# A change to a kernel

A Trainium2 kernel in raw Bass. Each change is traced through the code before it is run; then its result is given, and at the end why.

## The inputs

From the reference program:

~~~python
kernel_name = 'mk_adj_preln_d1_adj_r2_d63544'
_drawn_inputs = setup_inputs
def setup_inputs(seed: int=0):
    np.random.seed(seed)
    _w = jnp.asarray
    def _rec_inputs():
        import jax
        import jax.numpy as jnp
        _gk = jax.random.key(seed)
        x = -0.0001538 + 1 * jax.random.normal(jax.random.fold_in(_gk, 1), (128, 128, 384), jnp.float32)
        _a = jax.random.bernoulli(jax.random.fold_in(_gk, 2), 0.03125, (128, 128, 128))
        _a = jnp.logical_or(_a, jnp.swapaxes(_a, -1, -2))
        _a = jnp.logical_or(_a, jnp.eye(128, dtype=bool))
        adj = _a
        return (x, adj)
    x, adj = _rec_inputs()
    def _L0_gnn_setup():
        import jax, jax.numpy as jnp
        import numpy as np
        B, S, H = (4, 1024, 384)
        NUM_HEADS = 6
        HEAD_SIZE = H // NUM_HEADS
        NEG = -9000000000000000.0
        def _heads(x):
            b, s, _ = x.shape
            return x.reshape(b, s, NUM_HEADS, HEAD_SIZE).transpose(0, 2, 1, 3)
        key = jax.random.key(seed)
        ks = jax.random.split(key, 10)
        seq_inputs = jax.random.normal(ks[0], (B, S, H), dtype=jnp.float32)
        gm = jax.random.randint(ks[1], (B, S, S), 0, 2) > 0
        graph_mask = gm | jnp.eye(S, dtype=bool)[None]
        sc = 1.0 / np.sqrt(H)
        Wq = jax.random.normal(ks[2], (H, H), dtype=jnp.float32) * sc
        bq = jnp.zeros((H,), dtype=jnp.float32)
        Wk = jax.random.normal(ks[3], (H, H), dtype=jnp.float32) * sc
        bk = jnp.zeros((H,), dtype=jnp.float32)
        Wv = jax.random.normal(ks[4], (H, H), dtype=jnp.float32) * sc
        bv = jnp.zeros((H,), dtype=jnp.float32)
        Wf = jax.random.normal(ks[5], (H, H), dtype=jnp.float32) * sc
        bf = jnp.zeros((H,), dtype=jnp.float32)
        return {'seq_inputs': seq_inputs, 'Wq': Wq, 'bq': bq, 'Wk': Wk, 'bk': bk, 'Wv': Wv, 'bv': bv, 'Wf': Wf, 'bf': bf, 'graph_mask': graph_mask}
    _L0_gnn_all = _L0_gnn_setup()
    _L0_gnn_in = {k: v for k, v in _L0_gnn_all.items() if k in ('Wq', 'bq', 'Wk', 'bk', 'Wv', 'bv', 'Wf', 'bf')}
    del _L0_gnn_all
    return {'x': x, 'adj': adj, 'L0_gnn_Wq': _L0_gnn_in['Wq'], 'L0_gnn_bq': _L0_gnn_in['bq'], 'L0_gnn_Wk': _L0_gnn_in['Wk'], 'L0_gnn_bk': _L0_gnn_in['bk'], 'L0_gnn_Wv': _L0_gnn_in['Wv'], 'L0_gnn_bv': _L0_gnn_in['bv'], 'L0_gnn_Wf': _L0_gnn_in['Wf'], 'L0_gnn_bf': _L0_gnn_in['bf']}
def setup_inputs(seed=0):
    import zlib
    import numpy as np
    out = dict(_drawn_inputs(seed))
    spreads = {'L0_gnn_bq': (0.0, 0.784),
     'L0_gnn_bk': (0.0, 0.8),
     'L0_gnn_bv': (0.0, 0.1),
     'L0_gnn_bf': (0.0, 0.1)}
    factors = {}
    for name, (base, spread) in spreads.items():
        noise = np.random.default_rng([zlib.crc32(name.encode()), seed]).standard_normal(out[name].shape)
        drawn = base * np.exp(spread * noise) if base else spread * noise
        out[name] = jnp.asarray(drawn.astype(out[name].dtype))
    for name, factor in factors.items():
        out[name] = (out[name] * factor).astype(out[name].dtype)
    return out
~~~

## The kernel

This version passes the check below.

~~~python
from contextlib import ExitStack
import concourse.bass as bass
from concourse import mybir
ALU = mybir.AluOpType
ACT = mybir.ActivationFunctionType
F32 = mybir.dt.float32
F16 = mybir.dt.float16
BF16 = mybir.dt.bfloat16
U8 = mybir.dt.uint8
U32 = mybir.dt.uint32
AX_X = mybir.AxisListType.X
RMAX = bass.bass_isa.ReduceOp.max
P = 128
HEADS = 6
EPS = 1e-5
NEG = -9000000000000000.0
H_UP = 4.0
W_UP = 8.0
UP = H_UP * W_UP
PROJ_AHEAD = 2
TURN_AHEAD = 4
NORM_AHEAD = 5
STATS_AHEAD = 6
MASK_AHEAD = 2
TURN_BEHIND = 1
MIX_BEHIND = 2
OUT_BEHIND = 3
STORE_BEHIND = 6
RING = 16
UNROLL = 4
def gnn_kernel(nc: bass.Bass, x, adj, Wq, bq, Wk, bk, Wv, bv, Wf, bf, out):
    B, S, H = x.shape
    D = H // HEADS
    C = H // P
    PAIR = 2 * S
    V1 = D + 1
    assert S == P and C * P == H and B % UNROLL == 0
    x_pair = x.rearrange("(n a) t h -> n t a h", a=2)
    adj_pair = adj.rearrange("(n a) q k -> n q a k", a=2)
    out_pair = out.rearrange("(n a) t h -> n t a h", a=2)
    with ExitStack() as ctx:
        def sb(name, shape, dt):
            return ctx.enter_context(nc.sbuf_tensor(name, shape, dt))
        def psum(name, shape):
            return ctx.enter_context(nc.psum_tensor(name, shape, F32))
        def sem(name):
            return ctx.enter_context(nc.semaphore(name))
        w_raw = sb("w_raw", [P, 4, C, H], F32)
        w_hi = sb("w_hi", [P, 4, C, H], F16)
        w_lo = sb("w_lo", [P, 4, C, H], F16)
        b_raw = sb("b_raw", [P, 3, C], F32)
        b_up = sb("b_up", [P, 2, C], F32)
        bv_wide = sb("bv_wide", [P, C, P], F32)
        bf_rows = sb("bf_rows", [P, H], F32)
        out_bias = sb("out_bias", [P, H], F32)
        peak = sb("peak", [P, 8], F32)
        peak_all = sb("peak_all", [P, 8], F32)
        size = sb("size", [P, 4], F32)
        pow2 = sb("pow2", [P, 4], F32)
        pow2_inv = sb("pow2_inv", [P, 4], F32)
        w_scale = sb("w_scale", [P, 4], F32)
        consts = sb("consts", [P, 8], F32)
        exponent = sb("exponent", [P, 1], F32)
        score_scale = consts[:, 0:1]
        out_scale = consts[:, 1:2]
        x_in = sb("x_in", [P, 2, 2, H], F32)
        adj_in = sb("adj_in", [P, 2, 2, S], U8)
        stats = sb("stats", [P, 4, 6], F32)
        mean_var = sb("mean_var", [P, 4, 2], F32)
        var_eps = sb("var_eps", [P, 4], F32)
        rstd = sb("rstd", [P, 4], F32)
        above_mean = sb("above_mean", [P, 2, H], F32)
        resid = sb("resid", [P, RING * H], F32)
        mask = sb("mask", [P, 4, C * S], F32)
        h_rows = sb("h_rows", [P, 2, 2, H], F16)
        ht = sb("ht", [P, 2, 2, C, PAIR], F16)
        qk_hi = sb("qk_hi", [P, 2, 2, C, PAIR], F16)
        qk_lo = sb("qk_lo", [P, 2, 2, C, PAIR], F16)
        v_hi = sb("v_hi", [P, 4, HEADS, V1], F16)
        v_lo = sb("v_lo", [P, 4, HEADS, V1], F16)
        masked = sb("masked", [P, 2, C * S], F32)
        neg_max = sb("neg_max", [P, 2, C], F32)
        probs = sb("probs", [P, 2, 2, C, S], F32)
        p_rows = sb("p_rows", [P, 2, 2, HEADS * S], F16)
        pt = sb("pt", [P, 2, 2, 2, C, S], F16)
        inv_sum = sb("inv_sum", [P, HEADS], F32)
        context = sb("context", [P, H], F32)
        c_rows = sb("c_rows", [P, 2, 2, H], F16)
        ct = sb("ct", [P, 2, 2, C, S], F16)
        y_out = sb("y_out", [P, 2, 2, H], F32)
        ps_scores = psum("ps_scores", [P, 2, 512])
        ps_chunk = [psum(f"ps_chunk{i}", [P, 512]) for i in range(C)]
        ps_v = psum("ps_v", [P, 512])
        ps_ctx = psum("ps_ctx", [P, 512])
        ps_y = psum("ps_y", [P, 512])
        scores = ps_scores[:, :, 0:C * S].rearrange("p r (c k) -> p r c k", c=C)
        ctx_sum = ps_ctx[:, 0:HEADS * V1].rearrange("p (h d) -> p h d", h=HEADS)
        s_weights = [sem(f"s_weights{i}") for i in range(4)]
        s_small = sem("s_small")
        s_x = [sem(f"s_x{i}") for i in range(2)]
        s_adj = [sem(f"s_adj{i}") for i in range(2)]
        s_store = [sem(f"s_store{i}") for i in range(2)]
        s_ht = [sem(f"s_ht{i}") for i in range(2)]
        s_pt = [sem(f"s_pt{i}") for i in range(2)]
        s_ct = [sem(f"s_ct{i}") for i in range(2)]
        s_exponent = sem("s_exponent")
        s_peak = sem("s_peak")
        s_peak_all = sem("s_peak_all")
        s_scale = sem("s_scale")
        s_w_hi = sem("s_w_hi")
        s_w_lo = [sem(f"s_w_lo{i}") for i in range(4)]
        s_bv_wide = sem("s_bv_wide")
        s_bvwf = sem("s_bvwf")
        s_out_bias = sem("s_out_bias")
        s_ones = sem("s_ones")
        s_moments = sem("s_moments")
        s_mean_var = sem("s_mean_var")
        s_stats = sem("s_stats")
        s_rstd = sem("s_rstd")
        s_above = sem("s_above")
        s_resid = sem("s_resid")
        s_mask = sem("s_mask")
        s_h_hi = sem("s_h_hi")
        s_h_lo = sem("s_h_lo")
        s_chunk = [sem(f"s_chunk{i}") for i in range(C)]
        s_chunk_hi = [sem(f"s_chunk_hi{i}") for i in range(C)]
        s_chunk_lo = [sem(f"s_chunk_lo{i}") for i in range(C)]
        s_v = sem("s_v")
        s_v_hi = sem("s_v_hi")
        s_v_lo = sem("s_v_lo")
        s_scores = sem("s_scores")
        s_masked = sem("s_masked")
        s_max = sem("s_max")
        s_exp = sem("s_exp")
        s_p_hi = sem("s_p_hi")
        s_p_lo = sem("s_p_lo")
        s_pv = sem("s_pv")
        s_inv = sem("s_inv")
        s_context = sem("s_context")
        s_c_hi = sem("s_c_hi")
        s_c_lo = sem("s_c_lo")
        s_y = sem("s_y")
        s_out = sem("s_out")
        def done(eng, semaphore, k):
            if not isinstance(k, int) or k >= 0:
                eng.wait_ge(semaphore, k + 1)
        def landed(eng, semaphores, m, place, period):
            if not isinstance(m, int) or m >= 0:
                semaphore = semaphores[place * len(semaphores) // period]
                eng.wait_ge(semaphore, (m - place) * (16 // period) + 16)
        def has(g):
            return not isinstance(g, int) or 0 <= g < B
        FIRST = -STATS_AHEAD
        LOOP_FROM, LOOP_TO = 2 * UNROLL, B - 3 * UNROLL
        LAST = B - 2 + STORE_BEHIND
        def first_slots(slot, start, end):
            for g in range(start, end):
                slot(g, g % UNROLL)
        def run_slots(eng, slot, start):
            first_slots(slot, start, LOOP_FROM)
            with eng.Fori(LOOP_FROM, LOOP_TO - UNROLL + 1, UNROLL) as g0:
                for s in range(UNROLL):
                    slot(g0 + s if s else g0, s)
            for g in range(LOOP_TO, LAST + 1):
                slot(g, g % UNROLL)
        def at(s, ahead):
            return (s + ahead) % 4
        def pair_of(s, ahead):
            return at(s, ahead) // 2, at(s, ahead) % 2
        def split_matmuls(o, pairs, start, stop):
            for i, (w, m) in enumerate(pairs):
                last = nc.tensor.matmul(o, w, m, start=start and i == 0, stop=stop and i == len(pairs) - 1)
            return last
        block = ctx.enter_context(nc.Block())
        @block.sync
        def _(sp):
            def load_x(n, parity):
                sp.dma_start(x_in[:, parity, :, :], x_pair[n]).then_inc(s_x[parity], 16)
            def load_adj(n, parity):
                sp.dma_start(adj_in[:, parity, :, :], adj_pair[n]).then_inc(s_adj[parity], 16)
            def after(*stages):
                counts = [(semaphore, k + 1 if isinstance(k, int) else sp.to_reg(k + 1)) for semaphore, k in stages]
                for semaphore, count in counts:
                    if not isinstance(count, int) or count > 0:
                        sp.wait_ge(semaphore, count)
            def turn(to, rows, semaphore):
                sp.nop(nofuse=True)
                sp.dma_start_transpose(to, rows).then_inc(semaphore, 16)
            load_x(0, 0)
            for i, w in ((1, Wk), (3, Wf)):
                sp.dma_start(w_raw[:, i, :, :], w.rearrange("(c p) n -> p c n", p=P)).then_inc(s_weights[i], 16)
            load_x(1, 1)
            for n in range(2):
                load_adj(n, n)
            def slot(g, s):
                m = g + TURN_AHEAD
                if has(m):
                    parity, a = pair_of(s, TURN_AHEAD)
                    after((s_h_lo, m), (s_chunk[C - 1], m - 3 - a))
                    turn(ht[:, parity, :, :, a * S:(a + 1) * S].rearrange("p l c t -> p (l c) t"),
                         h_rows[:, a, :, :].rearrange("p l n -> p (l n)"), s_ht[a])
                m = g - TURN_BEHIND
                if has(m):
                    a = at(s, -TURN_BEHIND) % 2
                    after((s_p_lo, m), (s_pv, m - 2))
                    turn(pt[:, a, :, :, :, :].rearrange("p l r c q -> p (l r c) q"),
                         p_rows[:, a, :, :].rearrange("p l n -> p (l n)"), s_pt[a])
                m = g - MIX_BEHIND
                if has(m):
                    a = at(s, -MIX_BEHIND) % 2
                    after((s_c_lo, m), (s_y, m - 2))
                    turn(ct[:, a, :, :, :].rearrange("p l c t -> p (l c) t"),
                         c_rows[:, a, :, :].rearrange("p l n -> p (l n)"), s_ct[a])
                if s % 2:
                    return
                n = g // 2 if isinstance(g, int) else g >> 1
                if has(g - STORE_BEHIND):
                    parity, _ = pair_of(s, -STORE_BEHIND)
                    done(sp, s_out, g - STORE_BEHIND + 1)
                    sp.dma_start(out_pair[n - STORE_BEHIND // 2], y_out[:, parity, :, :]).then_inc(s_store[parity], 16)
                if has(g + MASK_AHEAD + 4) and has(g + MASK_AHEAD):
                    parity, _ = pair_of(s, MASK_AHEAD)
                    done(sp, s_mask, g + MASK_AHEAD + 1)
                    load_adj(n + MASK_AHEAD // 2 + 2, parity)
                if has(g + NORM_AHEAD + 3) and has(g + NORM_AHEAD - 1):
                    parity, _ = pair_of(s, NORM_AHEAD - 1)
                    done(sp, s_above, g + NORM_AHEAD)
                    done(sp, s_resid, g + NORM_AHEAD)
                    load_x(n + (NORM_AHEAD - 1) // 2 + 2, parity)
            run_slots(sp, slot, FIRST)
            for parity in range(2):
                sp.wait_ge(s_store[parity], 16 * (B // 4))
        @block.gpsimd
        def _(pool):
            nc.gpsimd.memset(exponent[:, :], -0.5).then_inc(s_exponent, 1)
            nc.gpsimd.memset(v_hi[:, :, :, D:V1], 1.0).then_inc(s_ones, 1)
            pool.wait_ge(s_exponent, 1)
            def residual(m, s, ahead):
                parity, a = pair_of(s, ahead)
                place = (m % RING if isinstance(m, int) else m & (RING - 1)) * H
                nc.gpsimd.tensor_tensor(resid[:, bass.ds(place, H)], x_in[:, parity, a, :], out_bias[:, :],
                                        ALU.add).then_inc(s_resid, 1)
            def slot(g, s):
                late = isinstance(g, int) and g < FIRST + 3
                if isinstance(g, int) and g == FIRST + 3:
                    pool.wait_ge(s_out_bias, 1)
                    for m in range(2):
                        residual(m, m, 0)
                p = g - TURN_BEHIND
                if has(p):
                    done(pool, s_p_hi, p)
                    a = at(s, -TURN_BEHIND) % 2
                    nc.gpsimd.tensor_tensor(p_rows[:, a, 1, :], probs[:, a, :, :, :].rearrange("p r c k -> p (r c k)"),
                                            p_rows[:, a, 0, :], ALU.subtract).then_inc(s_p_lo, 1)
                m = g + NORM_AHEAD
                if has(m):
                    i = at(s, NORM_AHEAD)
                    parity, a = pair_of(s, NORM_AHEAD)
                    done(pool, s_stats, m)
                    done(pool, s_h_lo, m - 2)
                    nc.gpsimd.tensor_tensor(rstd[:, i:i + 1], var_eps[:, i:i + 1], exponent[:, :],
                                            ALU.pow).then_inc(s_rstd, 1)
                    nc.gpsimd.tensor_scalar(above_mean[:, a, :], x_in[:, parity, a, :], mean_var[:, i, 0:1],
                                            mean_var[:, i, 0:1], ALU.max, ALU.subtract).then_inc(s_above, 1)
                k = g + MASK_AHEAD
                if has(k):
                    mask_parity, mask_a = pair_of(s, MASK_AHEAD)
                    landed(pool, s_adj, k, at(s, MASK_AHEAD), 4)
                    done(pool, s_masked, k - 4)
                if has(m) and not late:
                    residual(m, s, NORM_AHEAD)
                if has(k):
                    nc.gpsimd.tensor_scalar(mask[:, at(s, MASK_AHEAD), :].rearrange("p (c k) -> p c k", c=C),
                                            adj_in[:, mask_parity, mask_a, :].unsqueeze(1).broadcast_to([P, C, S]),
                                            -NEG, NEG, ALU.mult, ALU.add).then_inc(s_mask, 1)
            first_slots(slot, FIRST, FIRST + 3)
            pool.wait_ge(s_peak, 7)
            nc.gpsimd.partition_all_reduce(peak_all[:, :], peak[:, :], P, RMAX).then_inc(s_peak_all, 1)
            run_slots(pool, slot, FIRST + 3)
        @block.scalar
        def _(act):
            for i, b in enumerate((bq, bk, bv)):
                act.dma_start(b_raw[:, i, :], b.rearrange("(c p) -> p c", p=P),
                              allow_slow_non_contiguous=True).then_inc(s_small, 16)
            act.dma_start(bf_rows[:, :], bf.rearrange("(a n) -> a n", a=1).broadcast_to([P, H])).then_inc(s_small, 16)
            for i, w in ((0, Wq), (2, Wv)):
                act.dma_start(w_raw[:, i, :, :], w.rearrange("(c p) n -> p c n", p=P)).then_inc(s_weights[i], 16)
            act.wait_ge(s_small, 64)
            nc.scalar.copy(bv_wide[:, :, :], b_raw[:, 2, :].unsqueeze(2).broadcast_to([P, C, P])).then_inc(s_bv_wide, 1)
            def slot(g, s):
                k = g + PROJ_AHEAD
                parity, a = pair_of(s, PROJ_AHEAD)
                mix = g - MIX_BEHIND
                m = g + NORM_AHEAD
                def chunk(c):
                    if has(k):
                        done(act, s_chunk[c], k)
                        nc.scalar.activation(qk_hi[:, parity, a, c, :], ps_chunk[c][:, 0:PAIR], ACT.Identity,
                                             bias=b_up[:, a, c:c + 1]).then_inc(s_chunk_hi[c], 1)
                chunk(0)
                if has(mix):
                    done(act, s_context, mix)
                    landed(act, s_ct, mix - 2, at(s, -MIX_BEHIND) % 2, 2)
                    nc.scalar.activation(c_rows[:, at(s, -MIX_BEHIND) % 2, 0, :], context[:, :],
                                         ACT.Copy).then_inc(s_c_hi, 1)
                chunk(1)
                if has(g):
                    done(act, s_max, g)
                    done(act, s_p_lo, g - 2)
                    for r in range(2):
                        for c in range(C):
                            last = nc.scalar.activation(probs[:, s % 2, r, c, :], masked[:, r, c * S:(c + 1) * S],
                                                        ACT.Exp, bias=neg_max[:, r, c:c + 1])
                    last.then_inc(s_exp, 1)
                if has(k):
                    done(act, s_v, k)
                    if isinstance(k, int) and k == 0:
                        act.wait_ge(s_ones, 1)
                    nc.scalar.activation(v_hi[:, at(s, PROJ_AHEAD), :, 0:D],
                                         ps_v[:, 0:H].rearrange("p (h d) -> p h d", h=HEADS),
                                         ACT.Copy).then_inc(s_v_hi, 1)
                chunk(2)
                if has(g):
                    done(act, s_exp, g)
                    landed(act, s_pt, g - 2, s % 2, 2)
                    nc.scalar.activation(p_rows[:, s % 2, 0, :], probs[:, s % 2, :, :, :].rearrange("p r c k -> p (r c k)"),
                                         ACT.Copy).then_inc(s_p_hi, 1)
                if has(m):
                    i = at(s, NORM_AHEAD)
                    done(act, s_above, m)
                    done(act, s_rstd, m)
                    landed(act, s_ht, m - 2, i % 2, 2)
                    nc.scalar.activation(h_rows[:, i % 2, 0, :], above_mean[:, i % 2, :], ACT.Copy,
                                         scale=rstd[:, i:i + 1]).then_inc(s_h_hi, 1)
            first_slots(slot, FIRST, FIRST + 3)
            act.wait_ge(s_scale, 4)
            for i in range(4):
                nc.scalar.activation(w_hi[:, i, :, :], w_raw[:, i, :, :], ACT.Copy,
                                     scale=w_scale[:, i:i + 1]).then_inc(s_w_hi, 1)
            act.wait_ge(s_scale, 6)
            run_slots(act, slot, FIRST + 3)
        @block.vector
        def _(dve):
            def slot(g, s):
                k = g + PROJ_AHEAD
                parity, a = pair_of(s, PROJ_AHEAD)
                mix = g - MIX_BEHIND
                def chunk(c):
                    if has(k):
                        done(dve, s_chunk_hi[c], k)
                        nc.vector.scalar_tensor_tensor(qk_lo[:, parity, a, c, :], ps_chunk[c][:, 0:PAIR],
                                                       b_up[:, a, c:c + 1], qk_hi[:, parity, a, c, :], ALU.add,
                                                       ALU.subtract).then_inc(s_chunk_lo[c], 1)
                h = g + TURN_AHEAD
                if has(h):
                    i = at(s, TURN_AHEAD)
                    done(dve, s_h_hi, h)
                    nc.vector.scalar_tensor_tensor(h_rows[:, i % 2, 1, :], above_mean[:, i % 2, :], rstd[:, i:i + 1],
                                                   h_rows[:, i % 2, 0, :], ALU.mult, ALU.subtract).then_inc(s_h_lo, 1)
                m = g + STATS_AHEAD
                if has(m):
                    i = at(s, STATS_AHEAD)
                    xp, xa = pair_of(s, STATS_AHEAD)
                    landed(dve, s_x, m, i, 4)
                    nc.vector.bn_stats(stats[:, i, :], x_in[:, xp, xa, :]).then_inc(s_moments, 1)
                if has(g):
                    done(dve, s_scores, g)
                    done(dve, s_mask, g)
                    done(dve, s_exp, g - 1)
                    nc.vector.scalar_tensor_tensor(masked[:, :, :], ps_scores[:, :, 0:C * S], score_scale,
                                                   mask[:, at(s, 0), :].unsqueeze(1).broadcast_to([P, 2, C * S]),
                                                   ALU.mult, ALU.add).then_inc(s_masked, 1)
                if has(m):
                    done(dve, s_moments, m)
                    done(dve, s_above, m - 4)
                if has(mix):
                    done(dve, s_pv, mix)
                    nc.vector.reciprocal(inv_sum[:, :], ctx_sum[:, :, D]).then_inc(s_inv, 1)
                    done(dve, s_c_lo, mix - 1)
                    done(dve, s_inv, mix)
                    nc.vector.tensor_tensor(context[:, :].rearrange("p (h d) -> p h d", h=HEADS), ctx_sum[:, :, 0:D],
                                            inv_sum[:, :].unsqueeze(2).broadcast_to([P, HEADS, D]),
                                            ALU.mult).then_inc(s_context, 1)
                if has(m):
                    nc.vector.bn_aggr(mean_var[:, i, :], stats[:, i, :]).then_inc(s_mean_var, 1)
                if has(g):
                    done(dve, s_masked, g)
                    nc.vector.tensor_reduce(neg_max[:, :, :], masked[:, :, :].rearrange("p r (c k) -> p r c k", c=C), AX_X,
                                            ALU.max, negate=True).then_inc(s_max, 1)
                if has(m):
                    done(dve, s_rstd, m - 4)
                    done(dve, s_mean_var, m)
                    nc.vector.tensor_scalar(var_eps[:, i:i + 1], mean_var[:, i, 1:2], H_UP ** -2, EPS * H_UP ** -2,
                                            ALU.mult, ALU.add).then_inc(s_stats, 1)
                chunk(0)
                chunk(1)
                if has(mix):
                    done(dve, s_c_hi, mix)
                    ca = at(s, -MIX_BEHIND) % 2
                    nc.vector.tensor_tensor(c_rows[:, ca, 1, :], context[:, :], c_rows[:, ca, 0, :],
                                            ALU.subtract).then_inc(s_c_lo, 1)
                if has(k):
                    done(dve, s_v_hi, k)
                    vi = at(s, PROJ_AHEAD)
                    nc.vector.tensor_tensor(v_lo[:, vi, :, 0:D],
                                            ps_v[:, 0:H].rearrange("p (h d) -> p h d", h=HEADS),
                                            v_hi[:, vi, :, 0:D], ALU.subtract).then_inc(s_v_lo, 1)
                chunk(2)
                y = g - OUT_BEHIND
                if has(y):
                    i = at(s, -OUT_BEHIND)
                    op, oa = pair_of(s, -OUT_BEHIND)
                    done(dve, s_y, y)
                    done(dve, s_resid, y)
                    landed(dve, s_store, y - 4, i, 4)
                    place = (y % RING if isinstance(y, int) else y & (RING - 1)) * H
                    nc.vector.scalar_tensor_tensor(y_out[:, op, oa, :], ps_y[:, 0:H], out_scale,
                                                   resid[:, bass.ds(place, H)], ALU.mult, ALU.add).then_inc(s_out, 1)
            first_slots(slot, FIRST, FIRST + 2)
            nc.vector.memset(peak[:, 6:8], 0.0).then_inc(s_peak, 1)
            dve.wait_ge(s_small, 64)
            nc.vector.tensor_reduce(peak[:, 4:6], b_raw[:, 0:2, :], AX_X, ALU.max,
                                    apply_absolute_value=True).then_inc(s_peak, 1)
            dve.wait_ge(s_peak, 2)
            nc.vector.tensor_scalar(peak[:, 4:6], peak[:, 4:6], 1.0 / P, None, ALU.mult).then_inc(s_peak, 1)
            for i in (1, 0, 3, 2):
                dve.wait_ge(s_weights[i], 16)
                nc.vector.tensor_reduce(peak[:, i:i + 1], w_raw[:, i, :, :].rearrange("p c n -> p (c n)"), AX_X,
                                        ALU.max, apply_absolute_value=True).then_inc(s_peak, 1)
            dve.wait_ge(s_peak_all, 1)
            nc.vector.tensor_tensor(peak_all[:, 0:2], peak_all[:, 0:2], peak_all[:, 4:6], ALU.max).then_inc(s_scale, 1)
            dve.wait_ge(s_scale, 1)
            nc.vector.tensor_scalar(size[:, :], peak_all[:, 0:4], 2.0 ** -30, 2.0 ** 40, ALU.max, ALU.min).then_inc(s_scale, 1)
            dve.wait_ge(s_scale, 2)
            nc.vector.tensor_scalar(pow2[:, :].bitcast(U32), size[:, :].bitcast(U32), 0x7F800000, None,
                                    ALU.bitwise_and).then_inc(s_scale, 1)
            dve.wait_ge(s_scale, 3)
            nc.vector.reciprocal(pow2_inv[:, :], pow2[:, :]).then_inc(s_peak, 1)
            dve.wait_ge(s_peak, 8)
            nc.vector.tensor_scalar(w_scale[:, :], pow2_inv[:, :], W_UP, None, ALU.mult).then_inc(s_scale, 1)
            nc.vector.scalar_tensor_tensor(score_scale, pow2[:, 0:1], 1.0 / (UP * UP * D ** 0.5), pow2[:, 1:2],
                                           ALU.mult, ALU.mult).then_inc(s_peak, 1)
            nc.vector.scalar_tensor_tensor(out_scale, pow2[:, 2:3], 1.0 / (UP * W_UP), pow2[:, 3:4],
                                           ALU.mult, ALU.mult).then_inc(s_peak, 1)
            dve.wait_ge(s_peak, 10)
            for i in range(2):
                nc.vector.tensor_scalar(b_up[:, i, :], b_raw[:, i, :], pow2_inv[:, i:i + 1], UP, ALU.mult,
                                        ALU.mult).then_inc(s_scale, 1)
            for i in range(4):
                dve.wait_ge(s_w_hi, i + 1)
                nc.vector.scalar_tensor_tensor(w_lo[:, i, :, :].rearrange("p c n -> p (c n)"),
                                               w_raw[:, i, :, :].rearrange("p c n -> p (c n)"), w_scale[:, i:i + 1],
                                               w_hi[:, i, :, :].rearrange("p c n -> p (c n)"), ALU.mult,
                                               ALU.subtract).then_inc(s_w_lo[i], 1)
                if i == 1:
                    dve.wait_ge(s_bvwf, 1)
                    nc.vector.tensor_tensor(out_bias[:, :], ps_ctx[:, 0:H], bf_rows[:, :], ALU.add).then_inc(s_out_bias, 1)
                    first_slots(slot, FIRST + 2, FIRST + 4)
            run_slots(dve, slot, FIRST + 4)
        @block.tensor
        def _(pe):
            pe.wait_ge(s_weights[3], 16)
            pe.wait_ge(s_bv_wide, 1)
            for c in range(C):
                last = nc.tensor.matmul(ps_ctx[:, 0:H], bv_wide[:, c, :], w_raw[:, 3, c, :], start=(c == 0),
                                        stop=(c == C - 1))
            last.then_inc(s_bvwf, 1)
            def slot(g, s):
                k = g + PROJ_AHEAD
                parity, a = pair_of(s, PROJ_AHEAD)
                cur, half = pair_of(s, 0)
                mix = g - MIX_BEHIND
                y = g - OUT_BEHIND
                def weights_ready(matrix):
                    if isinstance(g, int) and g <= OUT_BEHIND:
                        pe.wait_ge(s_w_lo[matrix], 1)
                def chunk(c):
                    feats = slice(c * P, (c + 1) * P)
                    pairs = []
                    for i in range(C):
                        pairs += [(w_hi[:, a, i, feats], ht[:, parity, 0, i, :]),
                                  (w_hi[:, a, i, feats], ht[:, parity, 1, i, :]),
                                  (w_lo[:, a, i, feats], ht[:, parity, 0, i, :])]
                    weights_ready(a)
                    done(pe, s_chunk_lo[c], k - 1)
                    split_matmuls(ps_chunk[c][:, 0:PAIR], pairs, True, True).then_inc(s_chunk[c], 1)
                if has(g):
                    if half == 0:
                        done(pe, s_chunk_lo[C - 1], g + 1)
                    done(pe, s_masked, g - 1)
                    tok = slice(half * S, (half + 1) * S)
                    for c in range(C):
                        for i, (q, kk) in enumerate(((qk_hi, qk_hi), (qk_lo, qk_hi), (qk_hi, qk_lo))):
                            for r in range(2):
                                rows = slice(r * D, (r + 1) * D)
                                last = nc.tensor.matmul(scores[:, r, c, :], q[rows, cur, 0, c, tok],
                                                        kk[rows, cur, 1, c, tok], start=(i == 0), stop=(i == 2))
                    last.then_inc(s_scores, 1)
                if has(mix):
                    pi = at(s, -MIX_BEHIND)
                    landed(pe, s_pt, mix, pi % 2, 2)
                    done(pe, s_v_lo, mix)
                    done(pe, s_context, mix - 1)
                    for h in range(HEADS):
                        p_hi, p_lo = (pt[:, pi % 2, l, h % 2, h // 2, :] for l in range(2))
                        nc.tensor.matmul(ctx_sum[:, h, :], p_hi, v_hi[:, pi, h, :], start=True, stop=False)
                        nc.tensor.matmul(ctx_sum[:, h, :], p_lo, v_hi[:, pi, h, :], start=False, stop=False)
                        last = nc.tensor.matmul(ctx_sum[:, h, 0:D], p_hi, v_lo[:, pi, h, 0:D], start=False, stop=True)
                    last.then_inc(s_pv, 1)
                if has(k):
                    if a == 0:
                        landed(pe, s_ht, k, 0, 2)
                        landed(pe, s_ht, k + 1, 1, 2)
                    chunk(0)
                    chunk(1)
                    done(pe, s_v_lo, k - 1)
                    tok = slice(a * S, (a + 1) * S)
                    pairs = []
                    for i in range(C):
                        pairs += [(ht[:, parity, 0, i, tok], w_hi[:, 2, i, :]),
                                  (ht[:, parity, 1, i, tok], w_hi[:, 2, i, :]),
                                  (ht[:, parity, 0, i, tok], w_lo[:, 2, i, :])]
                    weights_ready(2)
                    split_matmuls(ps_v[:, 0:H], pairs, True, True).then_inc(s_v, 1)
                    chunk(2)
                if has(y):
                    yi = at(s, -OUT_BEHIND) % 2
                    landed(pe, s_ct, y, yi, 2)
                    done(pe, s_out, y - 1)
                    pairs = []
                    for c in range(C):
                        pairs += [(ct[:, yi, 0, c, :], w_hi[:, 3, c, :]),
                                  (ct[:, yi, 1, c, :], w_hi[:, 3, c, :]),
                                  (ct[:, yi, 0, c, :], w_lo[:, 3, c, :])]
                    weights_ready(3)
                    split_matmuls(ps_y[:, 0:H], pairs, True, True).then_inc(s_y, 1)
            run_slots(pe, slot, FIRST)
_INS = ['x', 'adj', 'L0_gnn_Wq', 'L0_gnn_bq', 'L0_gnn_Wk', 'L0_gnn_bk', 'L0_gnn_Wv', 'L0_gnn_bv', 'L0_gnn_Wf',
        'L0_gnn_bf']
_OUTS = [((128, 128, 384), 'float32')]
def kernel(**inputs):
    import numpy as _np
    import concourse.bacc as _bacc
    from concourse import mybir as _mybir
    from concourse.bass_utils import run_bass_kernel_spmd as _run
    nc = _bacc.Bacc("TRN2", target_bir_lowering=False, num_devices=1)
    arrays, args = {}, []
    for name in _INS:
        a = _np.ascontiguousarray(inputs[name])
        arrays[f"in_{name}_dram"] = a
        args.append(nc.dram_tensor(f"in_{name}_dram", a.shape, _mybir.dt.from_np(a.dtype), kind="ExternalInput").ap())
    for i, (shape, dtype) in enumerate(_OUTS):
        dt = _mybir.dt.from_np(_np.dtype(dtype))
        args.append(nc.dram_tensor(f"out_{i}_dram", shape, dt, kind="ExternalOutput").ap())
    gnn_kernel(nc, *args)
    r = _run(nc, [arrays], core_ids=[0])
    got = tuple(r.results[0][f"out_{i}_dram"] for i in range(len(_OUTS)))
    return got[0]
~~~

## The check

Each version is built for the chip and then run in the instruction-level simulator with its race detector on. The run must end, and the outputs must be finite and agree with the reference within bounds. A version can fail by a data race, a semaphore race, a deadlock, NaN or inf, wrong values, a read of memory that it has not written, or a refusal by the build. The simulator fills memory that was never written with NaN and refuses most reads of bytes that still belong to an earlier tile.

## Change 1, to the kernel above

~~~diff
--- before.py
+++ after.py
@@ -67,6 +67,7 @@
         adj_in = sb("adj_in", [P, 2, 2, S], U8)
         stats = sb("stats", [P, 4, 6], F32)
         mean_var = sb("mean_var", [P, 4, 2], F32)
+        neg_mean = sb("neg_mean", [P, 4], F32)
         var_eps = sb("var_eps", [P, 4], F32)
         rstd = sb("rstd", [P, 4], F32)
         above_mean = sb("above_mean", [P, 2, H], F32)
@@ -187,9 +188,9 @@
                 sp.nop(nofuse=True)
                 sp.dma_start_transpose(to, rows).then_inc(semaphore, 16)
             load_x(0, 0)
-            for i, w in ((1, Wk), (3, Wf)):
+            load_x(1, 1)
+            for i, w in ((1, Wk), (2, Wv)):
                 sp.dma_start(w_raw[:, i, :, :], w.rearrange("(c p) n -> p c n", p=P)).then_inc(s_weights[i], 16)
-            load_x(1, 1)
             for n in range(2):
                 load_adj(n, n)
             def slot(g, s):
@@ -205,28 +206,27 @@
                     after((s_p_lo, m), (s_pv, m - 2))
                     turn(pt[:, a, :, :, :, :].rearrange("p l r c q -> p (l r c) q"),
                          p_rows[:, a, :, :].rearrange("p l n -> p (l n)"), s_pt[a])
+                n = g // 2 if isinstance(g, int) else g >> 1
+                if s % 2:
+                    m = g + MASK_AHEAD - 2
+                    if has(m + 4) and has(m):
+                        done(sp, s_mask, m)
+                        load_adj(n + MASK_AHEAD // 2 + 1, at(s, MASK_AHEAD - 2) // 2)
+                    m = g + NORM_AHEAD - 1
+                    if has(m + 4) and has(m):
+                        done(sp, s_above, m)
+                        done(sp, s_resid, m)
+                        load_x(n + NORM_AHEAD // 2 + 2, at(s, NORM_AHEAD - 1) // 2)
                 m = g - MIX_BEHIND
                 if has(m):
                     a = at(s, -MIX_BEHIND) % 2
                     after((s_c_lo, m), (s_y, m - 2))
                     turn(ct[:, a, :, :, :].rearrange("p l c t -> p (l c) t"),
                          c_rows[:, a, :, :].rearrange("p l n -> p (l n)"), s_ct[a])
-                if s % 2:
-                    return
-                n = g // 2 if isinstance(g, int) else g >> 1
-                if has(g - STORE_BEHIND):
+                if s % 2 == 0 and has(g - STORE_BEHIND):
                     parity, _ = pair_of(s, -STORE_BEHIND)
                     done(sp, s_out, g - STORE_BEHIND + 1)
                     sp.dma_start(out_pair[n - STORE_BEHIND // 2], y_out[:, parity, :, :]).then_inc(s_store[parity], 16)
-                if has(g + MASK_AHEAD + 4) and has(g + MASK_AHEAD):
-                    parity, _ = pair_of(s, MASK_AHEAD)
-                    done(sp, s_mask, g + MASK_AHEAD + 1)
-                    load_adj(n + MASK_AHEAD // 2 + 2, parity)
-                if has(g + NORM_AHEAD + 3) and has(g + NORM_AHEAD - 1):
-                    parity, _ = pair_of(s, NORM_AHEAD - 1)
-                    done(sp, s_above, g + NORM_AHEAD)
-                    done(sp, s_resid, g + NORM_AHEAD)
-                    load_x(n + (NORM_AHEAD - 1) // 2 + 2, parity)
             run_slots(sp, slot, FIRST)
             for parity in range(2):
                 sp.wait_ge(s_store[parity], 16 * (B // 4))
@@ -241,10 +241,10 @@
                 nc.gpsimd.tensor_tensor(resid[:, bass.ds(place, H)], x_in[:, parity, a, :], out_bias[:, :],
                                         ALU.add).then_inc(s_resid, 1)
             def slot(g, s):
-                late = isinstance(g, int) and g < FIRST + 3
-                if isinstance(g, int) and g == FIRST + 3:
+                late = isinstance(g, int) and g < FIRST + 4
+                if isinstance(g, int) and g == FIRST + 4:
                     pool.wait_ge(s_out_bias, 1)
-                    for m in range(2):
+                    for m in range(3):
                         residual(m, m, 0)
                 p = g - TURN_BEHIND
                 if has(p):
@@ -253,15 +253,6 @@
                     nc.gpsimd.tensor_tensor(p_rows[:, a, 1, :], probs[:, a, :, :, :].rearrange("p r c k -> p (r c k)"),
                                             p_rows[:, a, 0, :], ALU.subtract).then_inc(s_p_lo, 1)
                 m = g + NORM_AHEAD
-                if has(m):
-                    i = at(s, NORM_AHEAD)
-                    parity, a = pair_of(s, NORM_AHEAD)
-                    done(pool, s_stats, m)
-                    done(pool, s_h_lo, m - 2)
-                    nc.gpsimd.tensor_tensor(rstd[:, i:i + 1], var_eps[:, i:i + 1], exponent[:, :],
-                                            ALU.pow).then_inc(s_rstd, 1)
-                    nc.gpsimd.tensor_scalar(above_mean[:, a, :], x_in[:, parity, a, :], mean_var[:, i, 0:1],
-                                            mean_var[:, i, 0:1], ALU.max, ALU.subtract).then_inc(s_above, 1)
                 k = g + MASK_AHEAD
                 if has(k):
                     mask_parity, mask_a = pair_of(s, MASK_AHEAD)
@@ -273,17 +264,30 @@
                     nc.gpsimd.tensor_scalar(mask[:, at(s, MASK_AHEAD), :].rearrange("p (c k) -> p c k", c=C),
                                             adj_in[:, mask_parity, mask_a, :].unsqueeze(1).broadcast_to([P, C, S]),
                                             -NEG, NEG, ALU.mult, ALU.add).then_inc(s_mask, 1)
-            first_slots(slot, FIRST, FIRST + 3)
+                mix = g - MIX_BEHIND
+                if has(mix):
+                    done(pool, s_c_hi, mix)
+                    ca = at(s, -MIX_BEHIND) % 2
+                    nc.gpsimd.tensor_tensor(c_rows[:, ca, 1, :], context[:, :], c_rows[:, ca, 0, :],
+                                            ALU.subtract).then_inc(s_c_lo, 1)
+                m = g + STATS_AHEAD
+                if has(m):
+                    i = at(s, STATS_AHEAD)
+                    done(pool, s_stats, m)
+                    done(pool, s_h_lo, m - 4)
+                    nc.gpsimd.tensor_tensor(rstd[:, i:i + 1], var_eps[:, i:i + 1], exponent[:, :],
+                                            ALU.pow).then_inc(s_rstd, 1)
+            first_slots(slot, FIRST, FIRST + 4)
             pool.wait_ge(s_peak, 7)
             nc.gpsimd.partition_all_reduce(peak_all[:, :], peak[:, :], P, RMAX).then_inc(s_peak_all, 1)
-            run_slots(pool, slot, FIRST + 3)
+            run_slots(pool, slot, FIRST + 4)
         @block.scalar
         def _(act):
             for i, b in enumerate((bq, bk, bv)):
                 act.dma_start(b_raw[:, i, :], b.rearrange("(c p) -> p c", p=P),
                               allow_slow_non_contiguous=True).then_inc(s_small, 16)
             act.dma_start(bf_rows[:, :], bf.rearrange("(a n) -> a n", a=1).broadcast_to([P, H])).then_inc(s_small, 16)
-            for i, w in ((0, Wq), (2, Wv)):
+            for i, w in ((0, Wq), (3, Wf)):
                 act.dma_start(w_raw[:, i, :, :], w.rearrange("(c p) n -> p c n", p=P)).then_inc(s_weights[i], 16)
             act.wait_ge(s_small, 64)
             nc.scalar.copy(bv_wide[:, :, :], b_raw[:, 2, :].unsqueeze(2).broadcast_to([P, C, P])).then_inc(s_bv_wide, 1)
@@ -297,6 +301,18 @@
                         done(act, s_chunk[c], k)
                         nc.scalar.activation(qk_hi[:, parity, a, c, :], ps_chunk[c][:, 0:PAIR], ACT.Identity,
                                              bias=b_up[:, a, c:c + 1]).then_inc(s_chunk_hi[c], 1)
+                if has(m):
+                    i = at(s, NORM_AHEAD)
+                    parity_m, am = pair_of(s, NORM_AHEAD)
+                    done(act, s_stats, m)
+                    done(act, s_h_lo, m - 2)
+                    nc.scalar.activation(above_mean[:, am, :], x_in[:, parity_m, am, :], ACT.Relu,
+                                         bias=neg_mean[:, i:i + 1]).then_inc(s_above, 1)
+                    done(act, s_above, m)
+                    done(act, s_rstd, m)
+                    landed(act, s_ht, m - 2, am, 2)
+                    nc.scalar.activation(h_rows[:, am, 0, :], above_mean[:, am, :], ACT.Copy,
+                                         scale=rstd[:, i:i + 1]).then_inc(s_h_hi, 1)
                 chunk(0)
                 if has(mix):
                     done(act, s_context, mix)
@@ -325,20 +341,13 @@
                     landed(act, s_pt, g - 2, s % 2, 2)
                     nc.scalar.activation(p_rows[:, s % 2, 0, :], probs[:, s % 2, :, :, :].rearrange("p r c k -> p (r c k)"),
                                          ACT.Copy).then_inc(s_p_hi, 1)
-                if has(m):
-                    i = at(s, NORM_AHEAD)
-                    done(act, s_above, m)
-                    done(act, s_rstd, m)
-                    landed(act, s_ht, m - 2, i % 2, 2)
-                    nc.scalar.activation(h_rows[:, i % 2, 0, :], above_mean[:, i % 2, :], ACT.Copy,
-                                         scale=rstd[:, i:i + 1]).then_inc(s_h_hi, 1)
-            first_slots(slot, FIRST, FIRST + 3)
+            first_slots(slot, FIRST, FIRST + 4)
             act.wait_ge(s_scale, 4)
             for i in range(4):
                 nc.scalar.activation(w_hi[:, i, :, :], w_raw[:, i, :, :], ACT.Copy,
                                      scale=w_scale[:, i:i + 1]).then_inc(s_w_hi, 1)
             act.wait_ge(s_scale, 6)
-            run_slots(act, slot, FIRST + 3)
+            run_slots(act, slot, FIRST + 4)
         @block.vector
         def _(dve):
             def slot(g, s):
@@ -372,7 +381,6 @@
                                                    ALU.mult, ALU.add).then_inc(s_masked, 1)
                 if has(m):
                     done(dve, s_moments, m)
-                    done(dve, s_above, m - 4)
                 if has(mix):
                     done(dve, s_pv, mix)
                     nc.vector.reciprocal(inv_sum[:, :], ctx_sum[:, :, D]).then_inc(s_inv, 1)
@@ -389,16 +397,14 @@
                                             ALU.max, negate=True).then_inc(s_max, 1)
                 if has(m):
                     done(dve, s_rstd, m - 4)
+                    done(dve, s_above, m - 4)
                     done(dve, s_mean_var, m)
                     nc.vector.tensor_scalar(var_eps[:, i:i + 1], mean_var[:, i, 1:2], H_UP ** -2, EPS * H_UP ** -2,
-                                            ALU.mult, ALU.add).then_inc(s_stats, 1)
+                                            ALU.mult, ALU.add)
+                    nc.vector.tensor_scalar(neg_mean[:, i:i + 1], mean_var[:, i, 0:1], -1.0, None,
+                                            ALU.mult).then_inc(s_stats, 1)
                 chunk(0)
                 chunk(1)
-                if has(mix):
-                    done(dve, s_c_hi, mix)
-                    ca = at(s, -MIX_BEHIND) % 2
-                    nc.vector.tensor_tensor(c_rows[:, ca, 1, :], context[:, :], c_rows[:, ca, 0, :],
-                                            ALU.subtract).then_inc(s_c_lo, 1)
                 if has(k):
                     done(dve, s_v_hi, k)
                     vi = at(s, PROJ_AHEAD)
@@ -416,14 +422,14 @@
                     place = (y % RING if isinstance(y, int) else y & (RING - 1)) * H
                     nc.vector.scalar_tensor_tensor(y_out[:, op, oa, :], ps_y[:, 0:H], out_scale,
                                                    resid[:, bass.ds(place, H)], ALU.mult, ALU.add).then_inc(s_out, 1)
-            first_slots(slot, FIRST, FIRST + 2)
+            first_slots(slot, FIRST, FIRST + 4)
             nc.vector.memset(peak[:, 6:8], 0.0).then_inc(s_peak, 1)
             dve.wait_ge(s_small, 64)
             nc.vector.tensor_reduce(peak[:, 4:6], b_raw[:, 0:2, :], AX_X, ALU.max,
                                     apply_absolute_value=True).then_inc(s_peak, 1)
             dve.wait_ge(s_peak, 2)
             nc.vector.tensor_scalar(peak[:, 4:6], peak[:, 4:6], 1.0 / P, None, ALU.mult).then_inc(s_peak, 1)
-            for i in (1, 0, 3, 2):
+            for i in (0, 1, 3, 2):
                 dve.wait_ge(s_weights[i], 16)
                 nc.vector.tensor_reduce(peak[:, i:i + 1], w_raw[:, i, :, :].rearrange("p c n -> p (c n)"), AX_X,
                                         ALU.max, apply_absolute_value=True).then_inc(s_peak, 1)
@@ -455,7 +461,6 @@
                 if i == 1:
                     dve.wait_ge(s_bvwf, 1)
                     nc.vector.tensor_tensor(out_bias[:, :], ps_ctx[:, 0:H], bf_rows[:, :], ALU.add).then_inc(s_out_bias, 1)
-                    first_slots(slot, FIRST + 2, FIRST + 4)
             run_slots(dve, slot, FIRST + 4)
         @block.tensor
         def _(pe):
~~~

### Trace

1. Hunks in order.
 - New SBUF `neg_mean` [P,4] F32, 16 bytes a partition.
 - SP preamble: x pair 1 is loaded earlier. Wv moves to SP and Wf to Activation, on `s_weights[2]` and `s_weights[3]`.
 - SP slot: adj and x loads move to odd slots, between the `pt` and `ct` transposes, with new offsets. The store stays on even slots.
 - Pool: `late` bound becomes FIRST+4 and `range(3)`. The `above_mean` work leaves. `c_rows` low half arrives. `rstd` moves to g+6 at the slot's end.
 - Act: `above_mean` by Relu with `neg_mean`, and `h_hi`, move to the slot's start.
 - DVE: the `s_above` wait moves, `neg_mean` is added, the `c_rows` low half leaves, four slots run before the peaks, and the weight order changes.

2. adj loads. On odd g, `m = g`, so the wait is `s_mask` >= g+1 and the load is pair `n+2`, place `s//2`. At g=1, masks 0 and 1 are done and pair 2 goes to place 0. At g=115 (s=3), n=57 and pair 59 goes to place 1. The last is g=123, n=61, pair 63. Pool first needs pair 2 in slot 2, so the load is in time. Each pair is loaded once.

3. x loads. `m = g+4` and the pair is `n+4`. At g=-3: s=1, n=-2, m=1, pair 2, place 0, with waits `s_above` >= 2 and `s_resid` >= 2. At g=-1: n=-1, m=3, pair 3, place 1. The last is g=119, n=59, pair 63. Readers of the old bytes are bn_stats, Relu and residual. The first is covered because Act takes `s_stats` for m before Relu, and the other two are waited for directly. In the loop `g >> 1` with g0 a multiple of 4 and s=1 or 3 gives the right n.

4. Can startup close a cycle? SP stops in slot -3 until `s_resid` is 2, which needs `s_out_bias`.
 - DVE slots -6..-3 take stats of items 0..3, pairs 0 and 1, both loaded in SP's preamble.
 - DVE slot -4 needs `s_h_hi` for item 0: Act slot -5, which needs stats(0) and Pool's rstd(0) of slot -6. DVE slot -3 needs h_hi(1): Act slot -4.
 - Act slot -3 (m=2) needs h_lo(0), rstd(2) from Pool slot -4, and transpose 0 from SP slot -4. All come before SP's stop.
 - Pool slot -3 needs stats(3) from DVE slot -3.
 Then DVE reaches the peaks: 1+1+1+4 = 7 meets Pool's `s_peak` wait. `peak_all` leads to `s_scale` 4, Act writes `w_hi`, and PE's `s_bvwf` needs only Wf and `bv_wide`. `out_bias` follows, and Pool's three residuals free SP. PE slot -2 needs transposes 0 and 1; transpose 1 stands before the stop in SP slot -3. No cycle.

5. Residual count. The early three are 0, 1 and 2, then slot -2 gives g+5 = 3: none missing or doubled. `residual(2, 2, 0)` reads parity 1, a 0, right for item 2. Has Pool any wait that covers x having landed, now that `s_stats` is no longer waited just before? The rstd block of slot g-1 waited `s_stats` for item g+5, the item residual reads in slot g. For items 0..3 the slots up to -3 waited through stats(3). DVE took `s_x` before bn_stats, so the read is ordered. The ring still spans 16 rows; residual m overwrites row m-16, read by DVE long before the `s_stats` already seen.

6. Act's new front, `bias=neg_mean[:, i:i + 1]`. DVE writes `neg_mean` after `done(dve, s_mean_var, m)`, and that instruction carries the `s_stats` increment. Does the count also cover `var_eps`, whose own increment is gone? It is the preceding DVE instruction; the Trainium skill's ScalarE and PSUM material calls VectorE's queue strict FIFO, and its VectorE page says an instruction after another starts once the pipeline has emptied, while warning that this alone is no visibility fence for the next DVE read. Here the reader waits on the later instruction's completion, after the drain between them, so Pool's read of `var_eps` is covered. The two DVE instructions write different tensors and neither reads the other.
 Value: relu(x - mean) equals max(x, mean) - mean, and a 1.0 scale leaves one rounding. Relu is an available function and takes a [P,1] bias.

7. Reuse of small buffers. `neg_mean` slot i: DVE waits `s_above` m-4 before the rewrite. `var_eps`: `s_rstd` m-4. `rstd`: Pool waits `s_h_lo` m-4, and h_lo waited for h_hi, so both readers are done. `above_mean`: Act waits `s_h_lo` m-2. `mean_var`: bn_aggr no longer waits `s_above` m-4. Who orders it after the two tensor_scalar reads of m-4? The slot opens with `done(dve, s_h_hi, h)`, h = m-2, and Act's h_hi(m-2) waited `s_stats` m-2, later than those reads. Pool no longer reads `mean_var` at all, and Act does not read it.

8. `c_rows` low half on Pool. RAW: it waits `s_c_hi` mix, and Act waited `s_context` mix. WAR with transpose mix-2: Act's `landed(act, s_ct, mix - 2, ...)` precedes c_hi, so Pool inherits it. `context` is rewritten by DVE only after `s_c_lo` mix-1. `inv_sum` is rewritten before that wait; PE's pv(mix) waited `s_context` mix-1, so `s_pv` covers it. Operands are SBUF only, legal for Pool. `s_c_lo` has one incrementing engine; so has `s_above`.

9. Steady-state cycle, slot g.
 - Act's start needs stats(g+5), h_lo(g+3), rstd(g+5) and transpose g+3, all of slot g-1.
 - Pool slot g-1 needs c_hi(g-3), from Act slot g-1, and stats from DVE slot g-1.
 - DVE slot g-1 needs h_hi(g+3) from the start of Act slot g-2, c_lo(g-4) from Pool slot g-2, and x for g+5, whose load stands in SP slot g-1 or earlier. For even m = g+6 in DVE slot g, the load is SP slot g-1.
 - That load follows the `pt` transpose of g-2, needing p_lo(g-2), first in Pool slot g-1, after p_hi in Act slot g-2. Its own waits are above(g+3) in Act slot g-2 and resid(g+3) in Pool slot g-2.
 - SP slot g-2's `ct` transpose needs c_lo(g-4), Pool slot g-2, and y(g-6).
 Every edge points backward or to an earlier place in the same slot.

10. Tail and PSUM. Pool's c_lo for item 127 is in slot 129, below LAST = 132. rstd ends at g=121 and residual 127 at g=122, after it. The first PE write of `ps_ctx` for attention comes after `s_w_lo[2]`, incremented after the `out_bias` read. The weights moved between queues keep their semaphores. Transposes all stay on SP's queue, one stream, as the skill's DMA page asks.

11. Nothing fails. The riskiest new access is Pool's residual read of `x_in` with its former wait gone; `done(pool, s_stats, m)` with m = g+6 in the preceding slot closes it. Next is the bn_aggr rewrite, closed by `done(dve, s_h_hi, h)`. The remaining doubt is the uncounted `var_eps` write under a strict detector. The forecast is a pass.

Verdict before the run: it passes the check (chance of passing: 88 in 100).

### Result

The version passed the check.

## Why change 1 passed

A near version deadlocked:

~~~text
DeadlockException: Deadlock detected!
simulate(): machine quiescent with 33 timeline(s) still parked — deadlock:
  core 0 I-1606: parked on SemWait { wait: SyncWait { sync_type: semaphore, id: 119, ant_name: Some("s_peak_all"), wait_mode: sem_ge_imm, wait_value: Some(1), wait_reg: None }, receive_overhead_ns: 7 }
  core 0 I-2512: parked on SemWait { wait: SyncWait { sync_type: semaphore, id: 111, ant_name: Some("s_ht0"), wait_mode: sem_ge_imm, wait_value: Some(16), wait_reg: None }, receive_overhead_ns: 12 }
[cut]
~~~

From that version to this one (the hunks that bear on the fault; 6 others are left out):

~~~diff
--- before.py
+++ after.py
@@ -278,8 +278,8 @@
                     nc.gpsimd.tensor_tensor(rstd[:, i:i + 1], var_eps[:, i:i + 1], exponent[:, :],
                                             ALU.pow).then_inc(s_rstd, 1)
-            first_slots(slot, FIRST, FIRST + 3)
+            first_slots(slot, FIRST, FIRST + 4)
             pool.wait_ge(s_peak, 7)
             nc.gpsimd.partition_all_reduce(peak_all[:, :], peak[:, :], P, RMAX).then_inc(s_peak_all, 1)
-            run_slots(pool, slot, FIRST + 3)
+            run_slots(pool, slot, FIRST + 4)
         @block.scalar
         def _(act):
@@ -423,5 +423,5 @@
                     nc.vector.scalar_tensor_tensor(y_out[:, op, oa, :], ps_y[:, 0:H], out_scale,
                                                    resid[:, bass.ds(place, H)], ALU.mult, ALU.add).then_inc(s_out, 1)
-            first_slots(slot, FIRST, FIRST + 2)
+            first_slots(slot, FIRST, FIRST + 4)
             nc.vector.memset(peak[:, 6:8], 0.0).then_inc(s_peak, 1)
             dve.wait_ge(s_small, 64)
@@ -462,5 +462,4 @@
                     dve.wait_ge(s_bvwf, 1)
                     nc.vector.tensor_tensor(out_bias[:, :], ps_ctx[:, 0:H], bf_rows[:, :], ALU.add).then_inc(s_out_bias, 1)
-                    first_slots(slot, FIRST + 2, FIRST + 4)
             run_slots(dve, slot, FIRST + 4)
         @block.tensor
~~~

The easiest place to break was startup. Pool's `rstd` block now uses `m = g + STATS_AHEAD`, so slot -4 waits for `s_stats` of item 2 (3 counts) and slot -3 for item 3 (4 counts). Both slots stand before `partition_all_reduce`, which increments `s_peak_all`. DVE must therefore produce those statistics before `dve.wait_ge(s_peak_all, 1)`. The line `first_slots(slot, FIRST, FIRST + 4)` on DVE does so.

The near version ran only slots -6 and -5 there and left slots -4 and -3 behind `s_peak_all`. Pool stopped in slot -4 at the third `s_stats` count, while DVE waited for Pool's reduce. The message shows I-1606 parked on `s_peak_all`, the DVE side. The `s_ht0` wait for 16 is likely PE, held up downstream. Pool's own wait is not among the printed lines, so that half comes from the code.

The kernel before the change had the same DVE placement, but Pool's three early slots used `g + NORM_AHEAD` and reached only item 1, whose statistics DVE slot -5 supplied. The deciding rule comes from the code: no wait before the reduce may need work that DVE issues after its `s_peak_all` wait.

The trace in hindsight. Step 4 decided it. It matched "Pool slot -3 needs stats(3) from DVE slot -3" with four DVE slots before the peaks, and followed `s_h_hi` for items 0 and 1 back to Act slots -5 and -4. No step about slots, counts or semaphore order is false, but step 6 overstates the skill: its ScalarE page does not call VectorE's queue strict FIFO (the PSUM page does), and its VectorE page adds that a next instruction that is not held starts before the pipeline has emptied. The pass settles, for the simulator only, step 11's doubt about the `var_eps` write, whose own increment is gone, and the moved residual read of step 5. For the chip, step 6 rests on a full drain between the two VectorE instructions, which that page does not promise for an instruction that is not held; that was not run.

To carry over. When a lookahead grows in a block that also runs during startup, recompute the highest item each engine waits for before a one-time cross-engine exchange, and check that its producer issues that item before its own wait in the exchange.
